# A change to a kernel

A Trainium2 kernel in Tile for eight cores. Each change is traced through the code before it is run; then its result is given, and at the end why.

## The inputs

From the reference program:

~~~python
kernel_name = 'mk_perceiver_d1_seqx_r4_fdb3e6'
~~~

The reference program's inputs, by name, type and shape, before any split over the cores:

~~~text
x: bfloat16 [2, 64, 1024]
ctx_4096: bfloat16 [2, 1024, 1024]
mask_BxSxS2_ff0: bfloat16 [2, 64, 1024]
L0_xattn_wq: bfloat16 [1024, 4096]
L0_xattn_wk: bfloat16 [1024, 1024]
L0_xattn_wv: bfloat16 [1024, 1024]
L0_xattn_wo: bfloat16 [4096, 1024]
L0_ffn_A: bfloat16 [4, 16, 1024]
L0_ffn_B: bfloat16 [4, 1024, 16]
L0_ffn_Wr: bfloat16 [4, 1024]
~~~

## The kernel

This version passes the check below.

~~~python
import contextlib
import ml_dtypes
import numpy as np
import concourse.bass as bass
from concourse import mybir
BF = mybir.dt.bfloat16
F32 = mybir.dt.float32
ACTF = mybir.ActivationFunctionType
ALU = mybir.AluOpType
GROUPS = [list(range(8))]
EPS = 1e-5
BIG = 3.0e38
def input_shard_spec():
    c = ("core_a", "core_b", "hbm")
    return {
        "ctx_4096": (None, c, None),
        "L0_xattn_wq": (None, c),
        "L0_xattn_wo": (c, None),
    }
def _tables():
    bf = ml_dtypes.bfloat16
    inv = 1.0 / 10000.0 ** (np.arange(0, 128, 2, dtype=np.float32) / np.float32(128))
    pos = np.arange(1024, dtype=np.float32)
    ang = (pos[:, None] * inv[None, :].astype(np.float32)).astype(np.float32).astype(np.float64)
    t = {}
    t["ktab"] = np.concatenate([np.cos(ang), np.sin(ang)], 1).astype(np.float32)
    sc = np.float32(1.0 / np.sqrt(128.0))
    t["qtab"] = np.concatenate([t["ktab"][:64], t["ktab"][:64]], 0) * sc
    l = np.arange(512, dtype=np.float64)
    m = np.arange(256, dtype=np.float64)
    ae = 2 * np.pi * np.outer(l, m) / 512.0
    ao = 2 * np.pi * np.outer(l, 2 * m + 1) / 1024.0
    ec, es, oc, os_ = np.cos(ae), np.sin(ae), np.cos(ao), np.sin(ao)
    alt = np.where(np.arange(512) % 2 == 0, 1.0, -1.0)
    ec[:, 0] = alt
    es[:, 0] = 0.0
    fwd = np.concatenate([ec, oc, es, os_], 1)
    t["fwd"] = fwd.reshape(4, 128, 1024).transpose(1, 0, 2).astype(bf)
    iec = np.cos(ae).T * (2.0 / 1024)
    iec[0] = alt / 1024.0
    ies = np.sin(ae).T * (2.0 / 1024)
    ies[0] = 0.0
    inv_m = np.concatenate([iec, oc.T * (2.0 / 1024), ies, os_.T * (2.0 / 1024)], 0)
    t["invm"] = inv_m.reshape(8, 128, 512).transpose(1, 0, 2).astype(bf)
    f = np.concatenate([2 * m, 2 * m + 1])
    f[0] = 512.0
    wgt = np.full(512, 2.0 / 1024)
    wgt[0] = 1.0 / 1024
    j = np.arange(128)
    th = 2 * np.pi * np.outer(f, j) / 1024
    cj = np.stack([np.cos(th) * wgt[:, None], np.sin(th) * wgt[:, None]], 1)
    cj[0, 1] = 0.0
    t["cj"] = cj.reshape(4, 128, 2, 128).transpose(1, 0, 2, 3).astype(bf)
    ph = 2 * np.pi * np.outer(f, 128 * np.arange(8)) / 1024
    cC = np.stack([np.cos(ph), -np.sin(ph)], 0)
    cC = cC.reshape(2, 4, 128, 8).transpose(2, 0, 1, 3)
    t["cC"] = np.repeat(cC[..., None], 16, axis=-1).astype(bf)
    eye16 = np.eye(16)
    s1 = np.tile(eye16, (8, 1))
    dm = np.zeros((8, 16, 2, 4, 16))
    for c in range(8):
        dm[c, :, 0, c % 4, :] = eye16
        dm[c, :, 1, c % 4, :] = eye16 if c < 4 else -eye16
    t["cb"] = np.concatenate(
        [np.eye(128), dm.reshape(128, 128), s1, -s1, 0.5 * s1, -0.5 * s1, wgt.reshape(4, 128).T], 1
    ).astype(bf)
    bm = np.repeat(np.repeat(np.eye(8), 16, 0)[:, :, None], 8, 2).reshape(128, 64)
    tie = np.where(np.arange(128) < 64, 1.0, 1.0 - 2.0 ** -21)[:, None]
    t["cf"] = np.concatenate([bm, s1, tie, np.tile(s1, (1, 8))], 1).astype(np.float32)
    t["selT"] = s1.T.astype(np.float32)
    return {k: np.ascontiguousarray(v) for k, v in t.items()}
def kernel(tc, ins, outs):
    nc = tc.nc
    with tc.manual_schedule(engines={
        mybir.EngineType.PE, mybir.EngineType.DVE, mybir.EngineType.Activation, mybir.EngineType.SP,
        mybir.EngineType.Pool,
    }):
        _body(tc, nc, ins, outs)
def _body(tc, nc, ins, outs):
    tabs = _tables()
    d = {k: nc.inline_tensor(v, name="c_" + k) for k, v in tabs.items()}
    x = ins["x"][:, :, :].flatten_outer_dims()
    ctx = ins["ctx_4096"]
    mask = ins["mask_BxSxS2_ff0"]
    wq, wk, wv, wo = (ins["L0_xattn_" + n] for n in ("wq", "wk", "wv", "wo"))
    fA, fB, fWr = ins["L0_ffn_A"], ins["L0_ffn_B"], ins["L0_ffn_Wr"]
    out = outs[0]
    with (
        tc.sbuf_pool(name="const", bufs=1) as cp,
        tc.sbuf_pool(name="work", bufs=2) as wp,
        tc.psum_pool(name="ptp", bufs=2) as ptp,
        tc.psum_pool(name="pkv", bufs=2) as pkv,
        tc.psum_pool(name="psc", bufs=2) as psc,
        contextlib.ExitStack() as es,
    ):
        V, S, T, G = nc.vector, nc.scalar, nc.tensor, nc.gpsimd
        cb = cp.tile([128, 324], BF, name="cb")
        S.dma_start(cb[:, 0:128], d["cb"][:, 0:128])
        ident = cb[:, 0:128]
        S.preload_act_table_set("natural_log_exp_and_others")
        ctx_s = [cp.tile([128, 1024], BF, name=f"ctx{b}") for b in range(2)]
        for b in range(2):
            nc.sync.dma_start(ctx_s[b][:], ctx[b, :, :])
        wk_s = [cp.tile([128, 8, 256], BF, name=f"wk{p}") for p in range(4)]
        wv_s = [cp.tile([128, 8, 256], BF, name=f"wv{p}") for p in range(4)]
        def load_w(dst, w, p):
            cols = slice(p * 256, (p + 1) * 256)
            nc.sync.dma_start(dst[p][:], w[:, cols].rearrange("(k p) n -> p k n", p=128))
        def load_w2(dst, w, cols):
            for h in range(2):
                nc.sync.dma_start(
                    dst[:, 4 * h:4 * h + 4, :],
                    w[512 * h:512 * h + 512, cols].rearrange("(k p) n -> p k n", p=128),
                )
        load_w2(wk_s[0], wk, slice(0, 256))
        pid = nc.sync.partition_id()
        ktab = cp.tile([128, 128], F32, name="ktab_s")
        nc.sync.dma_start(ktab[:], d["ktab"][bass.ds(pid * 128, 128), :])
        load_w2(wk_s[1], wk, slice(256, 512))
        load_w2(wk_s[2], wk, slice(512, 768))
        x_s = cp.tile([128, 1024], BF, name="x_s")
        nc.sync.dma_start(x_s[:], x)
        load_w(wk_s, wk, 3)
        qtab = cp.tile([128, 128], F32, name="qtab_s")
        nc.sync.dma_start(qtab[:], d["qtab"][:, :])
        wq_s = cp.tile([128, 8, 512], BF, name="wq_s")
        load_w2(wq_s, wq, slice(0, 512))
        mask_s = cp.tile([128, 2, 1024], BF, name="mask_s")
        nc.sync.dma_start(mask_s[0:64, :, :], mask[:, :, :].rearrange("b t s -> t b s"))
        load_w(wv_s, wv, 0)
        load_w(wv_s, wv, 1)
        epsc = cp.tile([128, 1], F32, name="epsc")
        V.memset(epsc[:], EPS)
        ones = cp.tile([128, 128], F32, name="ones")
        G.memset(ones[:], 1.0)
        lg = cp.tile([16, 10], F32, name="lg")
        G.memset(lg[:], BIG)
        zero = cp.tile([128, 512], BF, name="zero")
        V.memset(zero[:], 0.0)
        pz = pkv.tile([128, 512], F32, name="kv")
        for _ in range(5):
            T.matmul(pz[:], zero[:, 0:128], zero[:], start=True, stop=True)
        ctxT = [cp.tile([128, 8, 128], BF, name=f"ctxT{b}") for b in range(2)]
        for b in range(2):
            for h in range(2):
                pt = (ptp, psc)[b].tile([128, 4, 128], BF, name=("pt", "sc")[b])
                for k in range(4):
                    kk = 4 * h + k
                    T.transpose(pt[:, k, :], ctx_s[b][:, kk * 128:(kk + 1) * 128], ident)
                if h == 0:
                    V.tensor_copy(ctxT[b][:, 0:4, :], pt[:])
                else:
                    S.copy(ctxT[b][:, 4:8, :], pt[:])
        def proj(w, p, mid=None):
            pk = pkv.tile([128, 2, 256], F32, name="kv")
            seq = [(b, 4 * kh + k) for kh in range(2) for b in range(2) for k in range(4)]
            for n, (b, k) in enumerate(seq):
                if n == 8 and mid:
                    mid()
                T.matmul(pk[:, b, :], ctxT[b][:, k, :], w[p][:, k, :], start=(n == 0), stop=(n == 15))
            return pk
        def rope(dst, ps, tab, scale=None):
            t1 = wp.tile([128, 4, 2, 64], BF, name="rt1")
            t2 = wp.tile([128, 4, 2, 64], BF, name="rt2")
            def mul(o, a, t):
                if scale is None:
                    V.tensor_tensor(o, a, t, ALU.mult)
                else:
                    V.scalar_tensor_tensor(o, a, scale, t, ALU.mult, ALU.mult)
            mul(
                t1[:].rearrange("p h i f -> p (h i) f"), ps.rearrange("p h i f -> p (h i) f"),
                tab[:, 0:64].unsqueeze(1).broadcast_to([128, 8, 64]),
            )
            s4 = tab[:, 64:128].unsqueeze(1).broadcast_to([128, 4, 64])
            for i in range(2):
                mul(t2[:, :, i, :], ps[:, :, 1 - i, :], s4)
            V.tensor_tensor(dst[:, :, 0, :], t1[:, :, 0, :], t2[:, :, 0, :], ALU.subtract)
            V.tensor_tensor(dst[:, :, 1, :], t1[:, :, 1, :], t2[:, :, 1, :], ALU.add)
        ksend = cp.tile([128, 8, 2, 128], BF, name="ksend")
        vsend = [cp.tile([128, 8, 128], BF, name=f"vsend{b}") for b in range(2)]
        krecv = cp.tile([128, 8, 2, 128], BF, name="krecv")
        vrecv = [cp.tile([128, 8, 128], BF, name=f"vrecv{b}") for b in range(2)]
        recv = [cp.tile([128, 512], BF, name=f"recv{n}") for n in range(2)]
        full = cp.tile([128, 1024], BF, name="full")
        krecv_f = krecv[:].rearrange("p r b f -> p r (b f)")
        cc = es.enter_context(tc.collective(
            replica_groups=GROUPS, sems=6,
            shared_outs=[krecv_f, vrecv[0][:], vrecv[1][:], recv[0][:], recv[1][:], full[:]],
        ))
        def krope(pk):
            kn = wp.tile([128, 4, 2, 64], BF, name="kn")
            rope(kn, pk[:].rearrange("p b (h i f) -> p (b h) i f", h=2, i=2), ktab)
            return kn
        def ktr(p, kn, evac=S.copy):
            pt = ptp.tile([128, 2, 2, 128], BF, name="pt")
            for h in range(2):
                for b in range(2):
                    T.transpose(pt[:, h, b, :], kn[:, b * 2 + h, :, :], ident[:])
            evac(ksend[:, 2 * p:2 * p + 2, :, :], pt[:])
        def vmm(pv, b, piece):
            for k in range(8):
                T.matmul(
                    pv[:, (piece % 2) * 256:(piece % 2 + 1) * 256], ctxT[b][:, k, :], wv_s[piece][:, k, :],
                    start=(k == 0), stop=(k == 7),
                )
        def vevac(pv, b, pair, evac=S.copy):
            evac(vsend[b][:, 4 * pair:4 * pair + 4, :], pv[:].rearrange("p (h d) -> p h d", h=4))
        def vtile():
            return pkv.tile([128, 512], F32, name="kv")
        def gate(ap):
            G.memset(ap, 0.0)
        def exchange(i, dst, src):
            inc = cc.remote_dma_broadcast_einops(
                dst, src, remote_sem=cc.sems[i], rearrange="R p S f -> S p R f",
            )
            cc.wait_inc(cc.sems[i], inc, acquire=[dst])
        pk0 = proj(wk_s, 0)
        kn0 = krope(pk0)
        pk1 = proj(wk_s, 1)
        kn1 = krope(pk1)
        sx = cp.tile([128, 2], F32, name="sx")
        junk = wp.tile([128, 1024], BF, name="junk")
        S.activation(junk[:], x_s[:], ACTF.Copy, accum_out=sx[:, 0:1])
        nmean = cp.tile([128, 1], F32, name="nmean")
        G.tensor_scalar(nmean[:], sx[:, 0:1], -1.0 / 1024, None, ALU.mult)
        pk2 = proj(wk_s, 2, mid=lambda: ktr(0, kn0))
        xm = wp.tile([128, 1024], BF, name="xm")
        S.activation(xm[:], x_s[:], ACTF.Identity, bias=nmean[:], scale=1.0)
        kn2 = krope(pk2)
        xmT = wp.tile([128, 8, 128], BF, name="xmT")
        def mid3():
            ktr(1, kn1, V.tensor_copy)
            for h in range(2):
                pt = psc.tile([128, 4, 128], BF, name="sc")
                for k in range(4):
                    kk = 4 * h + k
                    T.transpose(pt[:, k, :], xm[:, kk * 128:(kk + 1) * 128], ident)
                S.copy(xmT[:, 4 * h:4 * h + 4, :], pt[:])
        pk3 = proj(wk_s, 3, mid=mid3)
        junk = wp.tile([128, 1024], BF, name="junk")
        S.activation(junk[:], x_s[:], ACTF.Square, bias=nmean[:], scale=1.0, accum_out=sx[:, 1:2])
        kn3 = krope(pk3)
        ktr(2, kn2)
        V.tensor_copy(mask_s[64:128, :, :], mask_s[0:64, :, :])
        lnv = cp.tile([128, 1], F32, name="lnv")
        S.activation(lnv[:], sx[:, 1:2], ACTF.Ln, bias=epsc[:], scale=1.0 / 1024)
        rs = cp.tile([128, 1], F32, name="rs")
        S.activation(rs[:], lnv[:], ACTF.Exp, scale=-0.5)
        pq = psc.tile([128, 4, 2, 64], F32, name="sc")
        for k in range(8):
            T.matmul(pq[:], xmT[:, k, :], wq_s[:, k, :], start=(k == 0), stop=(k == 7))
        ktr(3, kn3)
        exchange(0, krecv_f, ksend[:].rearrange("p r b f -> p r (b f)"))
        gate(wv_s[2][0:1, 0, 0:1])
        load_w(wv_s, wv, 2)
        load_w(wv_s, wv, 3)
        wo_s = cp.tile([128, 4, 1024], BF, name="wo_s")
        nc.sync.dma_start(wo_s[:], wo[:, :].rearrange("(h p) n -> p h n", p=128))
        qh = wp.tile([128, 4, 2, 64], BF, name="kn")
        rope(qh, pq[:], qtab, rs[:])
        pv00 = vtile()
        vmm(pv00, 0, 0)
        pv10 = vtile()
        vmm(pv10, 1, 0)
        qT = cp.tile([128, 2, 4, 64], BF, name="qT")
        p2 = ptp.tile([128, 4, 128], BF, name="pt")
        for h in range(4):
            T.transpose(p2[:, h, :], qh[:, h, :, :], ident)
        V.tensor_copy(
            qT[:].rearrange("p b h t -> p h b t"), p2[:].rearrange("p h (b t) -> p h b t", b=2)
        )
        vmm(pv00, 0, 1)
        vevac(pv00, 0, 0)
        PT = [cp.tile([128, 8, 2, 128], BF, name=f"PT{b}") for b in range(2)]
        oT = cp.tile([128, 4, 2, 64], BF, name="oT")
        def scores(b, t):
            ps = psc.tile([128, 1024], F32, name="sc")
            for h in range(2):
                T.matmul(
                    ps[:, h * 512:(h + 1) * 512], qT[:, b, 2 * t:2 * t + 2, :],
                    krecv[:, 4 * h:4 * h + 4, b, :], start=True, stop=True,
                )
            sm = wp.tile([128, 1024], F32, name=f"sm{b}")
            mx = wp.tile([128, 1], F32, name=f"mx{b}")
            V.tensor_tensor_reduce(
                sm[:], ps[:], mask_s[:, b, :], 1.0, -BIG, ALU.add, ALU.max, mx[:]
            )
            nmx = wp.tile([128, 1], F32, name=f"nmx{b}")
            S.mul(nmx[:], mx[:], -1.0)
            return sm, nmx
        def expo(b, sm, nmx):
            pp = wp.tile([128, 1024], BF, name=f"pp{b}")
            ss = wp.tile([128, 1], F32, name=f"ss{b}")
            S.activation(pp[:], sm[:], ACTF.Exp, bias=nmx[:], scale=1.0, accum_out=ss[:])
            return pp, ss
        def diag(b, ss):
            rr = wp.tile([128, 1], F32, name="rr")
            V.reciprocal(rr[:], ss[:])
            dg = wp.tile([128, 128], BF, name=f"dg{b}")
            V.tensor_scalar(dg[:], ident, rr[:], None, ALU.mult)
            return dg
        def ptrans(b, t, pp, dg):
            for h in range(2):
                if h == 0:
                    pt = ptp.tile([128, 4, 128], F32, name="pt")
                else:
                    pt = psc.tile([128, 4, 128], F32, name="sc")
                for k in range(4):
                    kk = h * 4 + k
                    T.matmul(pt[:, k, :], pp[:, kk * 128:(kk + 1) * 128], dg[:], start=True, stop=True)
                if h == 0:
                    V.tensor_copy(PT[b][:, 0:4, t, :], pt[:])
                else:
                    S.copy(PT[b][:, 4:8, t, :], pt[:])
        def av(b):
            po = pkv.tile([128, 4, 64], F32, name="kv")
            for k in range(8):
                T.matmul(po[:], vrecv[b][:, k, :], PT[b][:, k, :, :], start=(k == 0), stop=(k == 7))
            V.tensor_copy(oT[:, :, b, :], po[:])
        pp00, ss00 = expo(0, *scores(0, 0))
        pp01, ss01 = expo(0, *scores(0, 1))
        vmm(pv10, 1, 1)
        pp10, ss10 = expo(1, *scores(1, 0))
        pv01 = vtile()
        vmm(pv01, 0, 2)
        sc11 = scores(1, 1)
        vevac(pv10, 1, 0)
        pv11 = ptp.tile([128, 512], F32, name="pt")
        vmm(pv11, 1, 2)
        vmm(pv01, 0, 3)
        pp11, ss11 = expo(1, *sc11)
        dg00 = diag(0, ss00)
        dg01 = diag(0, ss01)
        dg10 = diag(1, ss10)
        vevac(pv01, 0, 1, V.tensor_copy)
        exchange(1, vrecv[0][:], vsend[0][:])
        gate(cb[0:1, 128:129])
        nc.sync.dma_start(cb[:, 128:324], d["cb"][:, 128:324])
        ptrans(0, 0, pp00, dg00)
        vmm(pv11, 1, 3)
        dg11 = diag(1, ss11)
        vevac(pv11, 1, 1)
        exchange(2, vrecv[1][:], vsend[1][:])
        id8 = cp.tile([128, 128], BF, name="id8")
        G.tensor_scalar(id8[:], ident, 0.125, None, ALU.mult)
        awn = cp.tile([68, 2, 512], BF, name="awn")
        nc.sync.dma_start(awn[0:64, :, :], fA[:, :, :].rearrange("e r (i f) -> (e r) i f", i=2))
        nc.sync.dma_start(awn[64:68, :, :], fWr[:, :].rearrange("e (i f) -> e i f", i=2))
        bn = cp.tile([128, 4, 8, 16], BF, name="bn")
        nc.sync.dma_start(
            bn[:].rearrange("p e k r -> p e (k r)"), fB[:, :, :].rearrange("e (p k) r -> p e (k r)", p=128)
        )
        fwd = cp.tile([128, 4, 1024], BF, name="fwd")
        gate(fwd[0:1, 0, 0:1])
        nc.sync.dma_start(fwd[:], d["fwd"][:, :, :])
        ptrans(0, 1, pp01, dg01)
        ptrans(1, 0, pp10, dg10)
        aw2 = cp.tile([68, 8, 128], BF, name="aw2")
        for i, op in ((0, ALU.add), (1, ALU.subtract)):
            G.tensor_tensor(
                aw2[:, 4 * i:4 * i + 4, :].rearrange("p k f -> p (k f)"), awn[:, 0, :], awn[:, 1, :], op
            )
        bnp = cp.tile([128, 8, 4, 16], BF, name="bnp")
        G.tensor_copy(bnp[:].rearrange("p k e r -> p e k r"), bn[:])
        ptrans(1, 1, pp11, dg11)
        av(0)
        av(1)
        pw = [psc.tile([128, 512], F32, name="sc") for _ in range(2)]
        for n in range(2):
            T.matmul(pw[n][:], id8[:], x_s[:, n * 512:(n + 1) * 512], start=True, stop=False)
        part = [cp.tile([128, 512], BF, name=f"part{n}") for n in range(2)]
        for n in range(2):
            sl = slice(n * 512, (n + 1) * 512)
            for h in range(4):
                T.matmul(pw[n][:], oT[:, h, :, :], wo_s[:, h, sl], start=False, stop=(h == 3))
            (V.tensor_copy, S.copy)[n](part[n][:], pw[n][:])
        for n in range(2):
            inc = cc.remote_dma_broadcast_einops(
                recv[n][:], part[n][:], remote_sem=cc.sems[3 + n], rearrange="R (S p) f -> S (R p) f",
                sizes={"p": 16},
            )
            cc.wait_inc(cc.sems[3 + n], inc, acquire=[recv[n][:]])
        invm = cp.tile([128, 8, 512], BF, name="invm_s")
        cC = cp.tile([128, 2, 4, 8, 16], BF, name="cC")
        gate(cC[0:1, 0, 0, 0, 0:1])
        nc.sync.dma_start(cC[:], d["cC"][:, :, :, :, :])
        cj = cp.tile([128, 4, 2, 128], BF, name="cj")
        nc.sync.dma_start(cj[:], d["cj"][:, :, :, :])
        cf = cp.tile([128, 209], F32, name="cf")
        nc.sync.dma_start(cf[:], d["cf"][:, :])
        selT = cp.tile([16, 128], F32, name="selT")
        nc.sync.dma_start(selT[:], d["selT"][:, :])
        nc.sync.dma_start(invm[:], d["invm"][:, :, :])
        dmat = cb[:, 128:256]
        sel = cb[:, 256:320].rearrange("p (i t) -> p i t", i=4)
        wgt0 = cb[:, 320:321]
        bmask = cf[:, 0:64].rearrange("p (c k) -> p c k", c=8)
        sel32 = cf[:, 64:80]
        tie = cf[:, 80:81]
        same_t = cf[:, 81:209]
        i16 = cb[0:16, 0:16]
        wgt32 = cp.tile([128, 1], F32, name="wgt32")
        V.tensor_copy(wgt32[:], wgt0)
        BT = cp.tile([64, 128, 8], BF, name="BT")
        pb = ptp.tile([64, 8, 128], BF, name="pt")
        for k in range(8):
            T.transpose(pb[:, k, :], bnp[:, k, :, :], ident)
        S.activation(BT[:].rearrange("e p k -> e k p"), pb[:], ACTF.Copy, scale=4.0)
        awT = cp.tile([128, 8, 68], BF, name="awT")
        pa = ptp.tile([128, 8, 68], BF, name="pt")
        for k in range(8):
            T.transpose(pa[:, k, :], aw2[:, k, :], ident[0:68, 0:68])
        V.tensor_copy(awT[:], pa[:])
        def butterfly(dst, s):
            for i in range(2):
                for j in range(4):
                    sl = slice(j * 128, (j + 1) * 128)
                    yield dst(i, j), recv[0][:, sl], sel[:, s, :], True
                    yield dst(i, j), recv[1][:, sl], sel[:, s + i, :], False
        pab = pkv.tile([128, 2, 4, 16], F32, name="kv")
        for o, l, r, first in butterfly(lambda i, j: pab[:, i, j, :], 0):
            T.matmul(o, l, r, start=first, stop=not first)
        ab = cp.tile([128, 2, 4, 16], BF, name="ab")
        V.tensor_copy(ab[:], pab[:])
        def dft(dst, src):
            for c in range(8):
                i = (c // 2) % 2
                for j in range(4):
                    T.matmul(
                        dst[:, c, :], fwd[:, j, c * 128:(c + 1) * 128], src[:, i, j, :],
                        start=(j == 0), stop=(j == 3),
                    )
        def dft_rows(dst, half):
            for c in range(4 * half, 4 * half + 4):
                i = (c // 2) % 2
                for j in range(4):
                    T.matmul(
                        dst[:, c % 4, :], fwd[:, j, c * 128:(c + 1) * 128], awT[:, 4 * i + j, :],
                        start=(j == 0), stop=(j == 3),
                    )
        pX = pkv.tile([128, 8, 16], F32, name="kv")
        dft(pX, ab)
        pEA = [psc.tile([128, 2, 512], F32, name="sc") for _ in range(2)]
        pEO = [t[:, 0, 0:64].rearrange("p (j t) -> p j t", j=4) for t in pEA]
        pAF = [t[:, 1, 0:272].rearrange("p (c r) -> p c r", c=4) for t in pEA]
        for n, (o, l, r, first) in enumerate(butterfly(lambda i, j: pEO[i][:, j, :], 2)):
            T.matmul(o, l, r, start=(n % 8 == 0), stop=False)
        sqx = cp.tile([128, 8, 16], F32, name="sqx")
        S.square(sqx[:], pX[:])
        P = cp.tile([128, 4, 16], BF, name="P")
        V.tensor_tensor(P[:], sqx[:, 0:4, :], sqx[:, 4:8, :], ALU.add)
        XX = cp.tile([128, 4, 4, 16], F32, name="XX")
        S.copy(XX[:, 0:2, :, :].rearrange("p a c t -> p (a c) t"), pX[:])
        S.copy(XX[:, 2, :, :], pX[:, 4:8, :])
        S.activation(XX[:, 3, :, :], pX[:, 0:4, :], ACTF.Copy, scale=-1.0)
        PC = [cp.tile([128, 4, 8, 16], BF, name=f"PC{i}") for i in range(2)]
        for i in range(2):
            V.tensor_tensor(
                PC[i][:], P[:].unsqueeze(2).broadcast_to([128, 4, 8, 16]), cC[:, i, :, :, :], ALU.mult
            )
        pv0 = ptp.tile([16, 1], F32, name="pt")
        for q in range(4):
            T.matmul(pv0[:], P[:, q, :], cj[:, q, 0, 0:1], start=(q == 0), stop=(q == 3))
        pc = pkv.tile([128, 128], F32, name="kv")
        for i in range(2):
            for q in range(4):
                T.matmul(
                    pc[:], PC[i][:, q, :, :].rearrange("p c t -> p (c t)"), cj[:, q, i, :],
                    start=(i == 0 and q == 0), stop=(i == 1 and q == 3),
                )
        ve = cp.tile([16, 1], F32, name="ve")
        V.tensor_scalar(ve[:], pv0[:], 1.0 / 1024, EPS, ALU.mult, ALU.add)
        sc2 = cp.tile([16, 2], F32, name="sc2")
        V.reciprocal(sc2[:, 0:1], ve[:])
        V.scalar_tensor_tensor(sc2[:, 1:2], pv0[:], -1.0, sc2[:, 0:1], ALU.mult, ALU.mult)
        lnv1 = cp.tile([16, 1], F32, name="lnv1")
        S.activation(lnv1[:], ve[:], ACTF.Ln)
        rs1 = cp.tile([16, 1], F32, name="rs1")
        S.activation(rs1[:], lnv1[:], ACTF.Exp, scale=-0.5)
        dr = cp.tile([16, 16], F32, name="dr")
        S.activation(dr[:], i16, ACTF.Copy, scale=rs1[:])
        pbc = ptp.tile([128, 2], F32, name="pt")
        T.matmul(pbc[:], selT[:], sc2[:], start=True, stop=True)
        bc = cp.tile([128, 2], F32, name="bc")
        S.copy(bc[:], pbc[:])
        dft_rows(pAF[0], 0)
        AF = cp.tile([128, 8, 68], BF, name="AF")
        co = cp.tile([128, 128], F32, name="co")
        V.tensor_scalar(co[:], pc[:], tie, None, ALU.mult)
        m8 = cp.tile([128, 8], F32, name="m8")
        V.max(m8[:], co[:])
        e = cp.tile([128, 128], F32, name="e")
        S.activation(e[:], co[:], ACTF.Exp, bias=bc[:, 1:2], scale=bc[:, 0:1])
        m8x = cp.tile([128, 8, 8], F32, name="m8x")
        V.tensor_tensor(m8x[:], bmask, m8[:].unsqueeze(1).broadcast_to([128, 8, 8]), ALU.mult)
        pg = ptp.tile([128, 64], F32, name="pt")
        T.matmul(pg[:], same_t, m8x[:].rearrange("p c k -> p (c k)"), start=True, stop=True)
        prb = pkv.tile([128, 16], F32, name="kv")
        T.matmul(prb[:], ones[0:16, :], dr[:], start=True, stop=True)
        dft_rows(pAF[1], 1)
        g64 = cp.tile([128, 64], F32, name="g64")
        V.tensor_copy(g64[:], pg[:])
        t8 = cp.tile([128, 8], F32, name="t8")
        V.max(t8[:], g64[:])
        S.activation(AF[:, 0, :], pAF[0][:, 0, :], ACTF.Copy, scale=wgt32[:])
        S.mul(AF[:, 1:4, :], pAF[0][:, 1:4, :], 2.0 / 1024)
        w = cp.tile([128, 128], BF, name="w")
        sw = cp.tile([128, 1], F32, name="sw")
        V.scalar_tensor_tensor(w[:], co[:], t8[:, 5:6], e[:], ALU.is_ge, ALU.mult, accum_out=sw[:])
        rB = cp.tile([128, 16], F32, name="rB")
        S.copy(rB[:], prb[:])
        pwt = ptp.tile([128, 2, 4, 16], F32, name="pt")
        T.matmul(pwt[:].rearrange("p i c t -> p (i c t)"), w[:], dmat, start=True, stop=True)
        rS = cp.tile([128, 16], F32, name="rS")
        V.tensor_scalar(rS[:], sel32, sw[:], None, ALU.mult)
        psb = pkv.tile([128, 16], F32, name="kv")
        T.matmul(psb[:], ones[:], rS[:], start=True, stop=True)
        wab = cp.tile([128, 2, 4, 16], BF, name="wab")
        V.tensor_copy(wab[:], pwt[:])
        pW = ptp.tile([128, 8, 16], F32, name="pt")
        dft(pW, wab)
        S.mul(AF[:, 4:8, :], pAF[1][:], 2.0 / 1024)
        sF = cp.tile([128, 16], F32, name="sF")
        V.reciprocal(sF[:], psb[:])
        V.tensor_tensor(sF[:], sF[:], rB[:], ALU.mult)
        XS = cp.tile([128, 4, 64], F32, name="XS")
        for i, eng in ((0, V), (1, G)):
            eng.tensor_tensor(
                XS[:, 2 * i:2 * i + 2, :].rearrange("p a (c t) -> p (a c) t", t=16),
                XX[:, 2 * i:2 * i + 2, :, :].rearrange("p a c t -> p (a c) t"),
                sF[:].unsqueeze(1).broadcast_to([128, 8, 16]), ALU.mult,
            )
        T1 = cp.tile([128, 2, 64], F32, name="T1")
        T2 = cp.tile([128, 2, 64], F32, name="T2")
        pWf = pW[:].rearrange("p (a c) t -> p a (c t)", a=2)
        V.tensor_tensor(T1[:], XS[:, 0:2, :], pWf[:, 0:1, :].broadcast_to([128, 2, 64]), ALU.mult)
        V.tensor_tensor(T2[:], XS[:, 2:4, :], pWf[:, 1:2, :].broadcast_to([128, 2, 64]), ALU.mult)
        Gm = cp.tile([128, 8, 16], BF, name="Gm")
        V.tensor_tensor(Gm[:].rearrange("p (a c) t -> p a (c t)", a=2), T1[:], T2[:], ALU.add)
        X2 = cp.tile([128, 8, 16], BF, name="X2")
        V.tensor_tensor(
            X2[:], Gm[:], XX[:, 0:2, :, :].rearrange("p a c t -> p (a c) t"), ALU.add
        )
        sq2 = cp.tile([128, 8, 16], BF, name="sq2")
        S.square(sq2[:], X2[:])
        def idft(i):
            cs = (2 * i, 2 * i + 1, 4 + 2 * i, 5 + 2 * i)
            for j in range(4):
                for c in cs:
                    T.matmul(
                        pEO[i][:, j, :], invm[:, c, j * 128:(j + 1) * 128], Gm[:, c, :],
                        start=False, stop=(j == 3 and c == cs[-1]),
                    )
        idft(0)
        pl = pkv.tile([16, 4], F32, name="kv")
        for c in range(8):
            T.matmul(pl[:], X2[:, c, :], AF[:, c, 64:68], start=(c == 0), stop=(c == 7))
        pq2 = pkv.tile([16, 1], F32, name="kv")
        for c in range(8):
            T.matmul(pq2[:], sq2[:, c, :], cj[:, c % 4, 0, 0:1], start=(c == 0), stop=(c == 7))
        idft(1)
        pmT = ptp.tile([64, 16], F32, name="pt")
        for c in range(8):
            T.matmul(pmT[:], AF[:, c, 0:64], X2[:, c, :], start=(c == 0), stop=(c == 7))
        V.tensor_copy(lg[:, 0:4], pl[:])
        g8 = cp.tile([16, 8], F32, name="g8")
        V.max(g8[:], lg[:])
        dl = cp.tile([16, 4], F32, name="dl")
        V.tensor_scalar(dl[:], lg[:, 0:4], g8[:, 6:7], None, ALU.subtract)
        rep = cp.tile([16, 10], F32, name="rep")
        V.match_replace(rep[:], g8[:], lg[:], BIG)
        xeo = cp.tile([128, 2, 4, 16], F32, name="xeo")
        for i in range(2):
            V.tensor_copy(xeo[:, i, :, :], pEO[i])
        xlh = cp.tile([128, 2, 4, 16], BF, name="xlh")
        for n, op in ((0, ALU.add), (1, ALU.subtract)):
            G.tensor_tensor(xlh[:, n, :, :], xeo[:, 0, :, :], xeo[:, 1, :, :], op)
        lnv2 = cp.tile([16, 1], F32, name="lnv2")
        S.activation(lnv2[:], pq2[:], ACTF.Ln, bias=epsc[0:16, :], scale=1.0 / 1024)
        rs2 = cp.tile([16, 1], F32, name="rs2")
        S.activation(rs2[:], lnv2[:], ACTF.Exp, scale=-0.5)
        eg = cp.tile([16, 4], F32, name="eg")
        S.activation(eg[:], dl[:], ACTF.Exp, scale=rs2[:])
        mT = cp.tile([64, 16], F32, name="mT")
        S.copy(mT[:], pmT[:])
        gs = cp.tile([16, 1], F32, name="gs")
        gx = cp.tile([16, 4], F32, name="gx")
        V.scalar_tensor_tensor(gx[:], rep[:, 0:4], BIG, eg[:], ALU.is_ge, ALU.mult, accum_out=gs[:])
        po = [(psc if n < 2 else pkv).tile([16, 256], F32, name="sc" if n < 2 else "kv") for n in range(4)]
        for n in range(4):
            for k in range(2):
                T.matmul(
                    po[n][:, k * 128:(k + 1) * 128], xlh[:, n // 2, (n % 2) * 2 + k, :], ident,
                    start=(k == 0), stop=False,
                )
        gr = cp.tile([16, 1], F32, name="gr")
        V.reciprocal(gr[:], gs[:])
        ge = cp.tile([16, 4, 16], BF, name="ge")
        V.scalar_tensor_tensor(
            ge[:], gx[:].unsqueeze(2).broadcast_to([16, 4, 16]), gr[:],
            rs2[:].unsqueeze(2).broadcast_to([16, 4, 16]), ALU.mult, ALU.mult,
        )
        pgt = ptp.tile([64, 16], F32, name="pt")
        T.matmul(pgt[:], ge[:].rearrange("p e r -> p (e r)"), i16, start=True, stop=True)
        gmT = cp.tile([64, 16], BF, name="gmT")
        V.tensor_tensor(gmT[:], mT[:], pgt[:], ALU.mult)
        ob = cp.tile([16, 1024], BF, name="ob")
        for n in range(4):
            T.matmul(po[n][:], gmT[:], BT[:, n * 32:(n + 1) * 32, :], start=False, stop=True)
            (V.tensor_copy if n % 2 == 0 else S.copy)(ob[:, n * 256:(n + 1) * 256], po[n][:])
        inc = cc.remote_dma_broadcast_einops(
            full[:], ob[:], remote_sem=cc.sems[5], repeat="R p f -> S (R p) f",
        )
        cc.wait_inc(cc.sems[5], inc, acquire=[full[:]])
        nc.sync.dma_start(out[:, :, :].flatten_outer_dims(), full[:])
~~~

## The check

Each version is built for the chip and then run in the instruction-level simulator with its race detector on. The run must end, and the outputs must be finite and agree with the reference within bounds. A version can fail by a data race, a semaphore race, a deadlock, NaN or inf, wrong values, a read of memory that it has not written, or a refusal by the build. The simulator fills memory that was never written with NaN and refuses most reads of bytes that still belong to an earlier tile. Tile gives a tile its slot at its first write; tiles of one tag take their slots in the order in which the code first writes them, while other ready work may be reordered; a deadlock over slots is found when the kernel is built.

## Change 1, to the kernel above

~~~diff
--- before.py
+++ after.py
@@ -133,8 +133,11 @@
         V.memset(epsc[:], EPS)
         ones = cp.tile([128, 128], F32, name="ones")
         G.memset(ones[:], 1.0)
-        lg = cp.tile([16, 10], F32, name="lg")
-        G.memset(lg[:], BIG)
+        onesb = cp.tile([1, 16], BF, name="onesb")
+        G.memset(onesb[:], 1.0)
+        pad = cp.tile([1, 10], BF, name="pad")
+        G.memset(pad[:], BIG)
+        G.memset(pad[:, 0:4], 0.0)
         zero = cp.tile([128, 512], BF, name="zero")
         V.memset(zero[:], 0.0)
         pz = pkv.tile([128, 512], F32, name="kv")
@@ -417,13 +420,19 @@
                     sl = slice(j * 128, (j + 1) * 128)
                     yield dst(i, j), recv[0][:, sl], sel[:, s, :], True
                     yield dst(i, j), recv[1][:, sl], sel[:, s + i, :], False
-        pab = pkv.tile([128, 2, 4, 16], F32, name="kv")
-        for o, l, r, first in butterfly(lambda i, j: pab[:, i, j, :], 0):
-            T.matmul(o, l, r, start=first, stop=not first)
+        pab = [pkv.tile([128, 4, 16], F32, name="kv") for _ in range(2)]
+        for i in range(2):
+            for j in range(4):
+                T.matmul(
+                    pab[i][:, j, :], recv[i][:, j * 128:(j + 1) * 128], sel[:, 0, :], start=True, stop=True
+                )
+        lo = cp.tile([128, 4, 16], F32, name="lo")
+        V.tensor_copy(lo[:], pab[0][:])
         ab = cp.tile([128, 2, 4, 16], BF, name="ab")
-        V.tensor_copy(ab[:], pab[:])
+        V.tensor_tensor(ab[:, 0, :, :], lo[:], pab[1][:], ALU.add)
+        V.tensor_tensor(ab[:, 1, :, :], lo[:], pab[1][:], ALU.subtract)
         def dft(dst, src):
-            for c in range(8):
+            for c in (0, 1, 4, 5, 2, 3, 6, 7):
                 i = (c // 2) % 2
                 for j in range(4):
                     T.matmul(
@@ -470,59 +479,54 @@
                 )
         ve = cp.tile([16, 1], F32, name="ve")
         V.tensor_scalar(ve[:], pv0[:], 1.0 / 1024, EPS, ALU.mult, ALU.add)
-        sc2 = cp.tile([16, 2], F32, name="sc2")
+        sc2 = cp.tile([16, 3], F32, name="sc2")
         V.reciprocal(sc2[:, 0:1], ve[:])
         V.scalar_tensor_tensor(sc2[:, 1:2], pv0[:], -1.0, sc2[:, 0:1], ALU.mult, ALU.mult)
         lnv1 = cp.tile([16, 1], F32, name="lnv1")
         S.activation(lnv1[:], ve[:], ACTF.Ln)
-        rs1 = cp.tile([16, 1], F32, name="rs1")
-        S.activation(rs1[:], lnv1[:], ACTF.Exp, scale=-0.5)
-        dr = cp.tile([16, 16], F32, name="dr")
-        S.activation(dr[:], i16, ACTF.Copy, scale=rs1[:])
-        pbc = ptp.tile([128, 2], F32, name="pt")
+        S.activation(sc2[:, 2:3], lnv1[:], ACTF.Exp, scale=0.5)
+        pbc = ptp.tile([128, 3], F32, name="pt")
         T.matmul(pbc[:], selT[:], sc2[:], start=True, stop=True)
-        bc = cp.tile([128, 2], F32, name="bc")
+        bc = cp.tile([128, 3], F32, name="bc")
         S.copy(bc[:], pbc[:])
         dft_rows(pAF[0], 0)
         AF = cp.tile([128, 8, 68], BF, name="AF")
+        m8 = cp.tile([128, 8], F32, name="m8")
+        V.max(m8[:], pc[:])
+        m8x = cp.tile([128, 8, 8], F32, name="m8x")
+        V.scalar_tensor_tensor(
+            m8x[:], m8[:].unsqueeze(1).broadcast_to([128, 8, 8]), tie, bmask, ALU.mult, ALU.mult
+        )
         co = cp.tile([128, 128], F32, name="co")
         V.tensor_scalar(co[:], pc[:], tie, None, ALU.mult)
-        m8 = cp.tile([128, 8], F32, name="m8")
-        V.max(m8[:], co[:])
         e = cp.tile([128, 128], F32, name="e")
         S.activation(e[:], co[:], ACTF.Exp, bias=bc[:, 1:2], scale=bc[:, 0:1])
-        m8x = cp.tile([128, 8, 8], F32, name="m8x")
-        V.tensor_tensor(m8x[:], bmask, m8[:].unsqueeze(1).broadcast_to([128, 8, 8]), ALU.mult)
         pg = ptp.tile([128, 64], F32, name="pt")
         T.matmul(pg[:], same_t, m8x[:].rearrange("p c k -> p (c k)"), start=True, stop=True)
-        prb = pkv.tile([128, 16], F32, name="kv")
-        T.matmul(prb[:], ones[0:16, :], dr[:], start=True, stop=True)
+        selS = cp.tile([128, 16], F32, name="selS")
+        G.tensor_scalar(selS[:], sel32, bc[:, 2:3], None, ALU.mult)
         dft_rows(pAF[1], 1)
-        g64 = cp.tile([128, 64], F32, name="g64")
-        V.tensor_copy(g64[:], pg[:])
         t8 = cp.tile([128, 8], F32, name="t8")
-        V.max(t8[:], g64[:])
+        V.max(t8[:], pg[:])
         S.activation(AF[:, 0, :], pAF[0][:, 0, :], ACTF.Copy, scale=wgt32[:])
         S.mul(AF[:, 1:4, :], pAF[0][:, 1:4, :], 2.0 / 1024)
         w = cp.tile([128, 128], BF, name="w")
         sw = cp.tile([128, 1], F32, name="sw")
         V.scalar_tensor_tensor(w[:], co[:], t8[:, 5:6], e[:], ALU.is_ge, ALU.mult, accum_out=sw[:])
-        rB = cp.tile([128, 16], F32, name="rB")
-        S.copy(rB[:], prb[:])
         pwt = ptp.tile([128, 2, 4, 16], F32, name="pt")
         T.matmul(pwt[:].rearrange("p i c t -> p (i c t)"), w[:], dmat, start=True, stop=True)
         rS = cp.tile([128, 16], F32, name="rS")
-        V.tensor_scalar(rS[:], sel32, sw[:], None, ALU.mult)
+        V.tensor_scalar(rS[:], selS[:], sw[:], None, ALU.mult)
         psb = pkv.tile([128, 16], F32, name="kv")
         T.matmul(psb[:], ones[:], rS[:], start=True, stop=True)
         wab = cp.tile([128, 2, 4, 16], BF, name="wab")
-        V.tensor_copy(wab[:], pwt[:])
+        for i in range(2):
+            V.tensor_copy(wab[:, i, :, :], pwt[:, i, :, :])
         pW = ptp.tile([128, 8, 16], F32, name="pt")
         dft(pW, wab)
         S.mul(AF[:, 4:8, :], pAF[1][:], 2.0 / 1024)
         sF = cp.tile([128, 16], F32, name="sF")
         V.reciprocal(sF[:], psb[:])
-        V.tensor_tensor(sF[:], sF[:], rB[:], ALU.mult)
         XS = cp.tile([128, 4, 64], F32, name="XS")
         for i, eng in ((0, V), (1, G)):
             eng.tensor_tensor(
@@ -551,10 +555,11 @@
                         pEO[i][:, j, :], invm[:, c, j * 128:(j + 1) * 128], Gm[:, c, :],
                         start=False, stop=(j == 3 and c == cs[-1]),
                     )
+        pl = pkv.tile([16, 10], F32, name="kv")
+        T.matmul(pl[:], onesb[:], pad[:], start=True, stop=False)
         idft(0)
-        pl = pkv.tile([16, 4], F32, name="kv")
         for c in range(8):
-            T.matmul(pl[:], X2[:, c, :], AF[:, c, 64:68], start=(c == 0), stop=(c == 7))
+            T.matmul(pl[:, 0:4], X2[:, c, :], AF[:, c, 64:68], start=False, stop=(c == 7))
         pq2 = pkv.tile([16, 1], F32, name="kv")
         for c in range(8):
             T.matmul(pq2[:], sq2[:, c, :], cj[:, c % 4, 0, 0:1], start=(c == 0), stop=(c == 7))
@@ -562,13 +567,12 @@
         pmT = ptp.tile([64, 16], F32, name="pt")
         for c in range(8):
             T.matmul(pmT[:], AF[:, c, 0:64], X2[:, c, :], start=(c == 0), stop=(c == 7))
-        V.tensor_copy(lg[:, 0:4], pl[:])
         g8 = cp.tile([16, 8], F32, name="g8")
-        V.max(g8[:], lg[:])
+        V.max(g8[:], pl[:])
         dl = cp.tile([16, 4], F32, name="dl")
-        V.tensor_scalar(dl[:], lg[:, 0:4], g8[:, 6:7], None, ALU.subtract)
+        V.tensor_scalar(dl[:], pl[:, 0:4], g8[:, 6:7], None, ALU.subtract)
         rep = cp.tile([16, 10], F32, name="rep")
-        V.match_replace(rep[:], g8[:], lg[:], BIG)
+        V.match_replace(rep[:], g8[:], pl[:], BIG)
         xeo = cp.tile([128, 2, 4, 16], F32, name="xeo")
         for i in range(2):
             V.tensor_copy(xeo[:, i, :, :], pEO[i])
@@ -579,6 +583,8 @@
         S.activation(lnv2[:], pq2[:], ACTF.Ln, bias=epsc[0:16, :], scale=1.0 / 1024)
         rs2 = cp.tile([16, 1], F32, name="rs2")
         S.activation(rs2[:], lnv2[:], ACTF.Exp, scale=-0.5)
+        dr1 = cp.tile([16, 16], F32, name="dr1")
+        G.tensor_scalar(dr1[:], i16, rs2[:], None, ALU.mult)
         eg = cp.tile([16, 4], F32, name="eg")
         S.activation(eg[:], dl[:], ACTF.Exp, scale=rs2[:])
         mT = cp.tile([64, 16], F32, name="mT")
@@ -586,6 +592,12 @@
         gs = cp.tile([16, 1], F32, name="gs")
         gx = cp.tile([16, 4], F32, name="gx")
         V.scalar_tensor_tensor(gx[:], rep[:, 0:4], BIG, eg[:], ALU.is_ge, ALU.mult, accum_out=gs[:])
+        ge = cp.tile([16, 4, 16], BF, name="ge")
+        V.tensor_copy(ge[:], gx[:].unsqueeze(2).broadcast_to([16, 4, 16]))
+        dr2 = cp.tile([16, 16], BF, name="dr2")
+        G.tensor_tensor(dr2[:], dr1[:], gs[:].broadcast_to([16, 16]), ALU.divide)
+        pgt = ptp.tile([64, 16], F32, name="pt")
+        T.matmul(pgt[:], ge[:].rearrange("p e r -> p (e r)"), dr2[:], start=True, stop=True)
         po = [(psc if n < 2 else pkv).tile([16, 256], F32, name="sc" if n < 2 else "kv") for n in range(4)]
         for n in range(4):
             for k in range(2):
@@ -593,15 +605,6 @@
                     po[n][:, k * 128:(k + 1) * 128], xlh[:, n // 2, (n % 2) * 2 + k, :], ident,
                     start=(k == 0), stop=False,
                 )
-        gr = cp.tile([16, 1], F32, name="gr")
-        V.reciprocal(gr[:], gs[:])
-        ge = cp.tile([16, 4, 16], BF, name="ge")
-        V.scalar_tensor_tensor(
-            ge[:], gx[:].unsqueeze(2).broadcast_to([16, 4, 16]), gr[:],
-            rs2[:].unsqueeze(2).broadcast_to([16, 4, 16]), ALU.mult, ALU.mult,
-        )
-        pgt = ptp.tile([64, 16], F32, name="pt")
-        T.matmul(pgt[:], ge[:].rearrange("p e r -> p (e r)"), i16, start=True, stop=True)
         gmT = cp.tile([64, 16], BF, name="gmT")
         V.tensor_tensor(gmT[:], mT[:], pgt[:], ALU.mult)
         ob = cp.tile([16, 1024], BF, name="ob")
~~~

### Trace

1. Hunks in order.
 - Setup: `lg` goes; `onesb` [1,16] and `pad` [1,10], both BF, arrive with three Pool memsets.
 - Butterfly: `pab` becomes two `kv` tiles [128,4,16]; `lo` (F32) is new; `ab` comes from an add and a subtract; `dft` visits c as 0,1,4,5,2,3,6,7.
 - Gate statistics: `sc2`, `pbc` and `bc` grow to 3 columns; `rs1`, `dr`, `prb`, `rB` go; `m8` reads `pc`; `m8x` folds in `tie`; `selS` is new; `t8` reads `pg`; `wab` is copied in halves.
 - Logits: `pl` becomes [16,10], seeded by a matmul before `idft(0)`; `max`, `tensor_scalar` and `match_replace` read it in PSUM.
 - Tail: `dr1` and `dr2` on Pool; `ge` is a plain copy; `pgt` moves ahead of `po`; `gr` goes.

2. `pad` holds BIG in bf16. Does 3.0e38 overflow? 2^127 is 1.7014e38 and the ratio is 1.7633; times 128 is 225.7, which rounds to 226, giving 3.004e38. That is finite. The second memset zeroes columns 0:4 after the first on the same engine; Tile tracks that overlap. Columns 4:10 hold six pads.

3. Does a pad of 3.004e38, unequal to BIG, break the selection? `V.max(g8[:], pl[:])` yields eight values: six pads, then the two largest logits at indices 6 and 7. `g8[:, 6:7]` is therefore the top logit, as before. `V.match_replace(rep[:], g8[:], pl[:], BIG)` writes fp32 BIG over the eight matches. `gx` tests only `rep[:, 0:4]` against the same fp32 immediate, so two logits pass. The pad's exact value is not compared with BIG in those columns. Closed.

4. `pl` accumulation. The seed `T.matmul(pl[:], onesb[:], pad[:], start=True, stop=False)` has K=1, M=16, N=10: it clears the bank's bits and then sets columns 0:10. The eight matmuls on `pl[:, 0:4]` use `start=False`, so they add onto 0. Does another start clear those bits between? `idft(0)` writes `pEO`, in `psc` banks, with no start; `pq2` starts in the other `kv` slot, and only after the c loop. The Trainium skill's PSUM page puts the zero region at one bank times the quadrants written, so `pl` is untouched. Columns 4:10 are written by the seed before any read. The final `stop` names only 0:4; the skill says the last flag has no effect, so the bytes are right.

5. `kv` slots, two of them: `pab[0]` s0, `pab[1]` s1, `pX` s0, `pc` s1, `psb` s0, `pl` s1, `pq2` s0, `po[2]` s1, `po[3]` s0. `pX` waits for the `lo` copy, which the `ab` operations follow; its own first matmul reads `ab`, so that wait is already met. `pc` waits for both `ab` operations. `psb` waits for the `pX` readers `sqx` and `XX`, earlier work. `pl` waits for `pc`'s readers `m8` and `co`; both precede `w`, hence `Gm`. `pq2` waits for `sF`'s reciprocal. `po[2]` waits for `rep`, `po[3]` for `lnv2`; neither needs `po`. No cycle arises.

6. `pt` slots: `pv0`, `pbc`, `pg`, `pwt`, `pW`, `pmT`, `pgt` alternate. `pwt` follows `pbc` in its slot, whose reader `bc` is done before `e`. `pgt` follows `pW`, read by `T1` and `T2`. `pg` is released by `V.max(t8[:], pg[:])`, ahead of `w`. Pool sizes do not grow: [128,8,64]-class tiles of one bank still dominate `pt`, and `sc` stays at two banks.

7. Butterfly values. `sel[:, 0]` is `s1`, and `sel[:, 1]` is `-s1`. Old `pab` i=0 was r0+r1 and i=1 was r0-r1; `lo` plus and minus `pab[1]` gives the same. Eight matmuls each have `start=True, stop=True`; for j=1 the bits of j=0 are cleared but not its data, and nothing accumulates there. Each `tensor_tensor` has one PSUM input, `pab[1]`, since `lo` is in SBUF; that respects the one-PSUM-input limit.

8. `dft` order. For c=4, i = (4//2)%2 = 0; c=2 and 3 give i=1. So 0,1,4,5 use half 0 and 2,3,6,7 half 1; every c writes `dst[:, c, :]` once, and each four-matmul group ends before the next start. Both `wab` halves are written by the loop before their readers, a dependency Tile sees.

9. Threshold equality. `co` is fl(pc*tie). `m8x` is (m8*tie)*bmask. Could the rounded values differ, so that `co >= t8[5]` drops the threshold element? `m8` holds raw `pc` values, the first product is the same fp32 product, and `bmask` is 1 or 0. Multiplication by a positive `tie` is monotone per partition, so the top eight match. The `same_t` matmul is unchanged and `t8` reads its fp32 output directly. Shapes: `m8` [128,1,8] broadcast to [128,8,8], `bmask` [128,8,8], `tie` [128,1]; all start at partition 0.

10. Scaling. Column 2 of `sc2` is exp(0.5 ln ve), the square root. It is written by ScalarE while columns 0 and 1 come from VectorE; the matmul reading `sc2[:]` depends on all three. `selT` spreads it to partition p as token p%16. `selS` times `sw`, summed by `ones`, gives sqrt(ve_t) times the sum of weights; its reciprocal is the old rs1 over the sum. `rS` reads `selS`, so Pool's write precedes it by a tracked dependency. `lnv1` is still produced; no remaining line reads `rs1`, `rB` or `dr`.

11. Operands. `selS`, `dr1` and `dr2` run on Pool with `sel32`, `bc`, `i16`, `rs2`, `gs`: all SBUF, as the skill demands for that engine. `max`, `tensor_scalar` and `match_replace` read PSUM on VectorE, each with one PSUM tensor, and write SBUF. The skill's PSUM page allows VectorE reads of any dtype there. Is `ALU.divide` accepted on Pool? The skill does not say; this stays a small build risk.

12. Tail values. `dr1` is diag(rs2), `dr2` is diag(rs2/gs); off-diagonals are 0/gs. `gs` includes the top logit's exp(0)=1, so no division by zero. `ge` repeats `gx` over r, and `pgt[er,t]` = gx*rs2/gs, equal to the old product up to one extra bf16 rounding. `ge` and `dr2` are both BF.

13. Moving `pgt` ahead of `po` on TensorE: does it hang? `pgt` needs `ge` (VectorE after `gx`) and `dr2` (Pool after `xlh`, `dr1` and `gs`). `gx` needs `eg`, from `dl` and `rs2`, which need `pl` and `pq2`, both earlier on TensorE. `xeo` needs `idft(1)`, also earlier. Nothing before `pgt` waits on `po`. Closed.

14. Weighing: no certain fault emerges. The riskiest new access is the read of all ten `pl` columns after a partial accumulation, closed by the seed matmul's `start=True` over `pl[:]`. The residual doubts are Pool's divide and a builder view of the group's stop. The forecast is a pass.

Verdict before the run: it passes the check (chance of passing: 83 in 100).

### Result

The version was refused by the build.

~~~text
AssertionError: tensor_tensor on nc.gpsimd: divide with in0 dt.float32, in1 dt.float32 and out dt.bfloat16 has no Pool-engine datapath: with a floating-point out the Pool engine runs only pow, or add, subtract and mult on floating-point inputs (neuron-cc: NCC_IBIR766 "the Pool engine only supports pow/add/subtract/mult for float TensorTensor", or NCC_IXCG966 / NCC_IXCG083 when in0 is a 32- or 64-bit integer); use nc.vector.tensor_tensor
~~~

## Trying a fix

The message refuses `divide` in a `tensor_tensor` on `nc.gpsimd`: in0 and in1 are float32, out is bfloat16, and with a floating-point out Pool runs only pow, or add, subtract and mult on floating-point inputs. The one such line is `G.tensor_tensor(dr2[:], dr1[:], gs[:].broadcast_to([16, 16]), ALU.divide)`, added by the change: in0 is `dr1` and in1 is `gs`, both F32, and `dr2` is BF. Step 11 raised the question but left it as a small risk. A repair has to supply the same quotient on an engine that divides. The message names `nc.vector.tensor_tensor`; both inputs lie in SBUF at partition 0, so moving the one line suffices, without bringing back `gr`. The change's other new Pool arithmetic, `selS` and `dr1`, only multiplies and can stay.

~~~diff
--- before.py
+++ after.py
@@ -596,5 +596,5 @@
         V.tensor_copy(ge[:], gx[:].unsqueeze(2).broadcast_to([16, 4, 16]))
         dr2 = cp.tile([16, 16], BF, name="dr2")
-        G.tensor_tensor(dr2[:], dr1[:], gs[:].broadcast_to([16, 16]), ALU.divide)
+        V.tensor_tensor(dr2[:], dr1[:], gs[:].broadcast_to([16, 16]), ALU.divide)
         pgt = ptp.tile([64, 16], F32, name="pt")
         T.matmul(pgt[:], ge[:].rearrange("p e r -> p (e r)"), dr2[:], start=True, stop=True)
~~~

The refused Pool divide is gone and `dr2` keeps its values. VectorE now waits there for Pool's `dr1`, which needs `rs2` and follows `xlh`; `xlh` needs `xeo`, an earlier VectorE copy, so no cycle forms. No tile is added. What remains is a fault that the refusal hid: the PSUM reads of `pl` after a last matmul that names only columns 0:4, or rounding in the gates. Both look sound by the trace, so a pass is likely. Chance of passing: 87 in 100.

The patched version stopped with an error in the simulator.

~~~text
concourse.bass_interp.WorkerFailure: Worker process crashed during simulation: 1 (exit code 1), 2 (exit code 1), 3 (exit code 1), 4 (exit code 1), 5 (exit code 1), 6 (exit code 1), 7 (exit code 1), 8 (exit code 1)
Worker 1 raised NotImplementedError: DVE TensorTensor wait:S[Pool_88]>=18 out=[dt.bfloat16@dr2_965_set:[[16, 16], [1, 16]]] in=[dt.float32@dr1_954_set:[[16, 16], [1, 16]], dt.float32@gs_960_set:[[1, 16], [0, 16]]] op=AluOpType.divide  update:S[DVE_88]++1 layer=timed_kernel: divide has no VectorE implementation on trn2 (neuron-cc rejects it); use GpSimd
(The other workers' errors are in this exception's `raised`, and on stderr.)
~~~

### A second try, on top of the first

The first try moved the divide off Pool, but its patch fell short: the cause named the refused engine, not an operation that VectorE also lacks. The message comes from worker 1, and all eight workers crashed. It names a DVE TensorTensor with out `dr2` in bfloat16, inputs `dr1` and `gs` in float32, and `op=AluOpType.divide`, which has no VectorE implementation on trn2. Its hint to use GpSimd does not help here, since the first run refused Pool this floating-point divide. The fault is thus `ALU.divide` itself, brought in by the change. A repair has to supply rs2/gs without a divide op: `V.reciprocal` of `gs` into a [16, 1] tile, then a multiply by `dr1`, which the first message allows on Pool. That keeps `dr2` on the change's engine and `pgt` ahead of `po`; no other printed line divides.

~~~diff
--- before.py
+++ after.py
@@ -596,5 +596,7 @@
         V.tensor_copy(ge[:], gx[:].unsqueeze(2).broadcast_to([16, 4, 16]))
         dr2 = cp.tile([16, 16], BF, name="dr2")
-        V.tensor_tensor(dr2[:], dr1[:], gs[:].broadcast_to([16, 16]), ALU.divide)
+        gr = cp.tile([16, 1], F32, name="gr")
+        V.reciprocal(gr[:], gs[:])
+        G.tensor_tensor(dr2[:], dr1[:], gr[:].broadcast_to([16, 16]), ALU.mult)
         pgt = ptp.tile([64, 16], F32, name="pt")
         T.matmul(pgt[:], ge[:].rearrange("p e r -> p (e r)"), dr2[:], start=True, stop=True)
~~~

Both operations have forms that the passing kernel used: `V.reciprocal` on `gs`, and a Pool `tensor_tensor` with F32 inputs and BF output, as for `xlh`. `gs` is at least about 1, so the reciprocal is finite. `gr` adds 32 bytes per partition. Pool waits for `gr`, whose VectorE chain needs nothing after `dr2`, so no cycle arises. The simulator may not have reached every later line, and a value error from the gate changes could still show. Chance of passing: 88 in 100.

The patched version passed the check.

The passing run confirms that the reciprocal and Pool multiply cure the refused divide; the patched version was not run on a chip. The try adds one VectorE instruction and a small tile, and gives up only the single-operation divide: `dr2` stays on Pool and `pgt` ahead of `po`. The multiply could also stand on VectorE. "moving the one line suffices" in the first try is false: VectorE lacks the operation too.

## Why change 1 failed

The two messages together decide the case: Pool's floating-point `tensor_tensor` has no divide, and VectorE's TensorTensor has no implementation of divide on trn2. The operation has to go, not only change engine. The kernel before the change broke neither rule: its Pool `tensor_tensor` calls use add, subtract and mult, and it divided by `gs` through `V.reciprocal(gr[:], gs[:])` and a multiply.

On a chip. The build refuses this version, so no program exists and nothing reaches a chip.

The trace in hindsight. Step 11 went wrong. It asked about Pool's divide, found nothing to support it and left it as "a small build risk"; step 14 then let a pass stand on it. Its check of the operands' memory was sound, but the operation itself stayed open. The printed code gave a signal: every other Pool `tensor_tensor` uses add, subtract or mult, and the removed tail divided through a VectorE reciprocal. That is a hint, while the rule itself needs knowledge of the builder, and the rule for VectorE showed only in the simulator.

One smaller slip: step 6 speaks of "[128,8,64]-class tiles"; no such `pt` tile is printed, though none of the tiles this change adds or alters under that tag exceeds one bank.

Step 14's other doubt, the group's stop on `pl[:, 0:4]`, stands unchanged in the patched version, which passed.

To carry over. When a change adds a floating-point `tensor_tensor`, check the ALU operation itself against what the engine runs, apart from operand memory and shapes; on trn2 a divide has no form on Pool or on VectorE there, so write it as `V.reciprocal` and a multiply.
